# A change to a kernel

A Trainium2 kernel in Tile for eight cores. Each change is traced through the code before it is run; then its result is given, and at the end why.

## The inputs

From the reference program:

~~~python
kernel_name = 'mk_adaln_d1_jaxref_r8_a4953c'
~~~

The reference program's inputs, by name, type and shape, before any split over the cores:

~~~text
L0_attn_X: bfloat16 [32, 256, 128]
L0_attn_W_q: bfloat16 [256, 128]
L0_attn_W_k: bfloat16 [256, 128]
L0_attn_W_v: bfloat16 [256, 128]
L0_attn_W_o: bfloat16 [128, 256]
L0_attn_lambda_q1: bfloat16 [16, 8]
L0_attn_lambda_k1: bfloat16 [16, 8]
L0_attn_lambda_q2: bfloat16 [16, 8]
L0_attn_lambda_k2: bfloat16 [16, 8]
L0_attn_rms_scale: bfloat16 [16]
L0_ffn_router_w: bfloat16 [8, 128]
L0_ffn_router_b: bfloat16 [8]
L0_ffn_gate_w: bfloat16 [8, 512, 128]
L0_ffn_up_w: bfloat16 [8, 512, 128]
L0_ffn_down_w: bfloat16 [8, 128, 512]
L0_c: bfloat16 [32, 128]
L0_wmod: bfloat16 [128, 768]
~~~

## The kernel

This version passes the check below.

~~~python
import concourse.bass as bass
import concourse.tile as tile
from concourse import mybir
from concourse.masks import make_identity
F32 = mybir.dt.float32
BF16 = mybir.dt.bfloat16
ALU = mybir.AluOpType
AF = mybir.ActivationFunctionType
I32 = mybir.dt.int32
AX = mybir.AxisListType
def input_shard_spec():
    sh = ("core_a", "core_b", "hbm")
    return {
        "L0_attn_X": (sh, None, None),
        "L0_c": (sh, None),
    }
def kernel(tc, ins, outs):
    nc = tc.nc
    pe, dve, act, pool, sp = nc.tensor, nc.vector, nc.scalar, nc.gpsimd, nc.sync
    x_in = ins["L0_attn_X"]
    NT, NB, NE = 8, 4, 8
    with (
        tc.sbuf_pool(name="const", bufs=1) as cst,
        tc.sbuf_pool(name="work", bufs=2) as wk,
        tc.sbuf_pool(name="probs", bufs=2) as wp,
        tc.psum_pool(name="psc", bufs=2) as psc,
        tc.psum_pool(name="pac", bufs=1) as pac,
        tc.psum_pool(name="pgu", bufs=2) as pgu,
        tc.psum_pool(name="pms", bufs=1) as pms,
    ):
        def view(t, shape, dt):
            n = 1
            for d in shape[1:]:
                n *= d
            t = t[:] if dt == F32 else t[:].bitcast(dt)
            t = t[:shape[0], :n]
            if len(shape) == 3:
                t = t.rearrange("p (a b) -> p a b", b=shape[2])
            elif len(shape) == 4:
                t = t.rearrange("p (a b c) -> p a b c", b=shape[2], c=shape[3])
            return t
        def misc(shape, dt=F32):
            return view(pms.tile([128, 512], F32, name="ms", tag="ms"), shape, dt)
        def gbank(shape, dt=F32):
            return view(pgu.tile([128, 512], F32, name="gu", tag="gu"), shape, dt)
        def acbank(shape, dt=F32):
            return view(pac.tile([128, 512], F32, name="ac", tag="ac"), shape, dt)
        def sbank():
            return psc.tile([128, 2, 512], F32, name="sc", tag="sc")
        x_sb = cst.tile([128, NT, 128], BF16, name="x_sb")
        xv = x_in.rearrange("b (s p) d -> p (b s) d", p=128)
        wraw = cst.tile([128, 6, 128], BF16, name="wraw")
        c_sb = cst.tile([4, 128], BF16, name="c_sb")
        wmod = cst.tile([128, 768], BF16, name="wmod")
        def wload(eng, i, n):
            eng.dma_start(out=wraw[:, 2 * i:2 * i + 2, :], in_=ins[n].rearrange("(a p) d -> p a d", p=128))
        act.dma_start(out=c_sb[:], in_=ins["L0_c"][:, :])
        sp.dma_start(out=x_sb[:, 0:2, :], in_=xv[:, 0:2, :])
        act.dma_start(out=wmod[:], in_=ins["L0_wmod"][:, :])
        wload(sp, 1, "L0_attn_W_k")
        wload(sp, 0, "L0_attn_W_q")
        wload(sp, 2, "L0_attn_W_v")
        sp.dma_start(out=x_sb[:, 2:8, :], in_=xv[:, 2:8, :])
        lam_raw = cst.tile([128, 4, 128], BF16, name="lam_raw")
        for i, n in enumerate(["lambda_q1", "lambda_k1", "lambda_q2", "lambda_k2"]):
            sp.dma_start(out=lam_raw[:, i, :], in_=ins["L0_attn_" + n].rearrange("h d -> (h d)").partition_broadcast(128))
        wo_raw = cst.tile([128, 256], BF16, name="wo_raw")
        sp.dma_start(out=wo_raw[:], in_=ins["L0_attn_W_o"][:, :])
        rms_bc = cst.tile([128, 16], BF16, name="rms_bc")
        sp.dma_start(out=rms_bc[:], in_=ins["L0_attn_rms_scale"][:].partition_broadcast(128))
        rb_bc = cst.tile([128, 8], BF16, name="rb_bc")
        sp.dma_start(out=rb_bc[:], in_=ins["L0_ffn_router_b"][:].partition_broadcast(128))
        rw_raw = cst.tile([8, 128], BF16, name="rw_raw")
        sp.dma_start(out=rw_raw[:], in_=ins["L0_ffn_router_w"][:, :])
        guT = wp.tile([128, 2, 2, 4, 512], BF16, name="guT", tag="pb1")
        dT = wp.tile([128, 4, 2, 512], BF16, name="dT", tag="pb0")
        sp.dma_start_transpose(out=dT[:].rearrange("p c e f -> p c (e f)"), in_=ins["L0_ffn_down_w"].rearrange("e h f -> (e h) f"))
        for j, n in enumerate(("gate", "up")):
            sp.dma_start_transpose(out=guT[:, j].rearrange("p e r f -> p (e r f)").unsqueeze(1),
                                   in_=ins["L0_ffn_%s_w" % n].rearrange("e f h -> (e f) h"))
        act.preload_act_table_set("natural_log_exp_and_others")
        guW = cst.tile([128, 2, 2, 4, 512], BF16, name="guW")
        dW = cst.tile([128, 8, 4, 128], BF16, name="dW")
        ident = cst.tile([128, 128], BF16, name="ident")
        make_identity(nc, ident[:])
        epsb = cst.tile([128, 1], F32, name="epsb")
        dve.memset(epsb[:], 1e-5)
        maskq = cst.tile([128, 12], F32, name="maskq")
        dve.tensor_reduce(out=maskq[:], in_=ident[:, 1:97].rearrange("p (j d) -> p j d", d=8), axis=AX.X, op=ALU.add)
        onec = cst.tile([128, 1], F32, name="onec")
        dve.tensor_copy(out=onec[:], in_=ident[:, 0:1])
        pk4 = cst.tile([128, 32, 4], BF16, name="pk4")
        for i in range(4):
            dve.memset(pk4[:, :, i], float(16 ** i))
        pool.affine_select(out=pk4[:], in_=pk4[:], pattern=[[-4, 32], [-1, 4]], compare_op=ALU.is_equal, fill=0.0,
                           base=127, channel_multiplier=-1)
        pack = cst.tile([128, 32], BF16, name="pack")
        with nc.allow_low_precision(reason="one non-zero power of two per sum"):
            dve.tensor_reduce(out=pack[:], in_=pk4[:], axis=AX.X, op=ALU.add)
        tagc = cst.tile([128, 1], F32, name="tagc")
        for b2 in range(4):
            dve.memset(tagc[32 * b2:32 * b2 + 32, :], float(8 * (b2 % 2) * 0x1111))
        onesh = cst.tile([128, 3, 128], BF16, name="onesh")
        dve.memset(onesh[:, 0], 1.0)
        dve.memset(onesh[:, 1:3], 0.0)
        dve.memset(onesh[:, 1, 0:64], 1.0)
        dve.memset(onesh[:, 2, 64:128], 1.0)
        xlh = [cst.tile([128, 2, 2, 128], BF16, name="xlh%d" % i) for i in range(2)]
        for xx in xlh:
            dve.memset(xx[:], 0.0)
        bd16 = cst.tile([128, 16], F32, name="bd16")
        dve.tensor_reduce(out=bd16[:], in_=ident[:].rearrange("p (j d) -> p j d", d=8), axis=AX.X, op=ALU.add)
        bd = cst.tile([128, 128], BF16, name="bd")
        dve.tensor_copy(out=bd[:].rearrange("p (j d) -> p j d", d=8), in_=bd16[:].unsqueeze(2).to_broadcast([128, 16, 8]))
        ones = cst.tile([128, 128], BF16, name="ones")
        dve.memset(ones[:], 1.0)
        hn = cst.tile([128, 1], F32, name="hn")
        flag = cst.tile([1, 1], I32, name="flag")
        wT = cst.tile([128, 2, 256], BF16, name="wT")
        wqa = cst.tile([128, 3, 128], BF16, name="wqa")
        wka = cst.tile([128, 3, 128], BF16, name="wka")
        dve.memset(wka[:], 0.0)
        dve.memset(wqa[:], 0.0)
        wvT = cst.tile([128, 256], BF16, name="wvT")
        va = cst.tile([128, NT, 16, 17], BF16, name="va")
        pool.memset(va[:, :, :, 16], 1.0)
        mv1 = cst.tile([128, NT, 2], F32, name="mv1")
        rs1 = cst.tile([128, NT], F32, name="rs1")
        hT = cst.tile([128, NT * 128], BF16, name="hT")
        modT = cst.tile([128, 6, 4], F32, name="modT")
        def rstd_of(eng, out, var, scale=1.0):
            n = out.shape[-1]
            v = wk.tile([128, 32], F32, name="nv", tag="nv")[:, :n]
            y = wk.tile([128, 32], F32, name="ny", tag="ny")[:, :n]
            a = wk.tile([128, 32], F32, name="na", tag="na")[:, :n]
            eng.tensor_scalar(out=v, in0=var, scalar1=scale, scalar2=1e-5, op0=ALU.mult, op1=ALU.add)
            eng.tensor_scalar(out=y.bitcast(I32), in0=v.bitcast(I32), scalar1=-0.5, scalar2=1597463007.0, op0=ALU.mult, op1=ALU.add)
            for it in range(2):
                eng.tensor_tensor(out=a, in0=y, in1=y, op=ALU.mult)
                eng.scalar_tensor_tensor(out=a, in0=a, scalar=-0.5, in1=v, op0=ALU.mult, op1=ALU.mult)
                eng.scalar_tensor_tensor(out=out if it == 1 else y, in0=a, scalar=1.5, in1=y, op0=ALU.add, op1=ALU.mult)
        def ln1_stats(t0, t1, mv=None, rs=None):
            own = mv is None
            if own:
                mv, rs = mv1[:, t0:t1], rs1[:, t0:t1]
            for t in range(t0, t1):
                st = wk.tile([128, 6], F32, name="st", tag="st")
                dve.bn_stats(out=st[:], in_=x_sb[:, t, :])
                dve.bn_aggr(out=mv[:, t - t0, :], in_=st[:])
            if t0:
                rstd_of(dve, rs, mv[:, :, 1])
            else:
                act.activation(out=rs, in_=mv[:, :, 1], func=AF.Ln, bias=epsb[:])
                act.activation(out=rs, in_=rs, func=AF.Exp, scale=-0.5)
        xh1 = {}
        def ln1_xh(b):
            xh1[b] = wk.tile([128, 2, 128], BF16, name="xha", tag="xha")
            for k in range(2):
                t = 2 * b + k
                dve.tensor_scalar(out=xh1[b][:, k, :], in0=x_sb[:, t, :], scalar1=mv1[:, t, 0:1], scalar2=rs1[:, t:t + 1],
                                  op0=ALU.subtract, op1=ALU.mult)
        def ln1_hT(b):
            pt = misc([128, 2, 128], BF16)
            for k in range(2):
                pe.transpose(pt[:, k, :], xh1[b][:, k, :], ident[:])
            dve.tensor_scalar(out=hT[:, b * 256:(b + 1) * 256], in0=pt[:].rearrange("p a d -> p (a d)"),
                              scalar1=modT[:, 1, b:b + 1], scalar2=modT[:, 0, b:b + 1], op0=ALU.mult, op1=ALU.add)
        pt = misc([128, 4], BF16)
        pe.transpose(pt, c_sb[:], ident[0:4, 0:4])
        cT = cst.tile([128, 4], F32, name="cT")
        dve.tensor_copy(out=cT[:], in_=pt)
        ec = cst.tile([128, 4], F32, name="ec")
        act.activation(out=ec[:], in_=cT[:], func=AF.Exp, scale=-1.0)
        dve.tensor_scalar(out=ec[:], in0=ec[:], scalar1=1.0, scalar2=None, op0=ALU.add)
        dve.reciprocal(out=ec[:], in_=ec[:])
        scT = cst.tile([128, 4], BF16, name="scT")
        dve.tensor_tensor(out=scT[:], in0=ec[:], in1=cT[:], op=ALU.mult)
        ln1_stats(0, 2)
        ln1_xh(0)
        def load_w(i):
            pt = gbank([128, 256], BF16)
            for a in range(2):
                pe.transpose(pt[:, a * 128:(a + 1) * 128], wraw[:, 2 * i + a, :], ident[:])
            if i < 2:
                dst = (wqa, wka)[i]
                act.copy(out=dst[:, 0:2, 1:97], in_=pt[:, 0:192].rearrange("p (c r) -> p c r", r=96))
                dve.tensor_copy(out=dst[:, 2, 1:65], in_=pt[:, 192:256])
                act.copy(out=wT[:, i], in_=pt[:])
            else:
                dve.tensor_copy(out=wvT[:], in_=pt[:])
        load_w(1)
        load_w(0)
        pm = misc([128, 6, 4])
        for j in range(6):
            pe.matmul(pm[:, j, :], lhsT=wmod[:, j * 128:(j + 1) * 128], rhs=scT[:], start=True, stop=True)
        dve.tensor_copy(out=modT[:], in_=pm[:])
        modr = cst.tile([128, 2, 4], F32, name="modr")
        dve.tensor_copy(out=modr[:], in_=pm[:, 0:2, :])
        for j in (1, 4):
            dve.tensor_scalar(out=modT[:, j, :], in0=modT[:, j, :], scalar1=1.0, scalar2=None, op0=ALU.add)
        ln1_hT(0)
        kn = cst.tile([128, 3, NT * 128], BF16, name="kn")
        qz = [cst.tile([128, 32, 256], BF16, name="qz%d" % i) for i in range(2)]
        pool.memset(qz[1][:].rearrange("p a b -> p (a b)").bitcast(F32), 0.0)
        last_q = [None]
        qst = {}
        last_slot = [None]
        def qk(b, c):
            ts = slice(256 * b, 256 * b + 256)
            pk = gbank([128, 2, 256])
            pe.matmul(pk[:, 0], lhsT=wka[:, c], rhs=hT[:, ts], start=True, stop=True)
            pe.matmul(pk[:, 1], lhsT=wqa[:, c], rhs=hT[:, ts], start=True, stop=True)
            act.activation(out=kn[:, c, ts], in_=pk[:, 0], func=AF.Identity, bias=onec[:])
            if c == 0:
                qst[b] = wk.tile([128, 3, 256], BF16, name="qs", tag="qs", bufs=3)
            dve.tensor_copy(out=qst[b][:, c], in_=pk[:, 1])
        def q_slots(b):
            q, z = qst[b], qz[b % 2]
            for j in range(12):
                r = slice(1 + 8 * j, 9 + 8 * j)
                n = 3 if j < 8 else 2
                last_slot[0] = sp.dma_start(out=z[r, j:j + 12 * (n - 1) + 1:12, :], in_=q[r, 0:n, :])
        def q_slots0(c):
            q, z = qst[0], qz[0]
            for j in range(12 if c < 2 else 8):
                o, i = z[:, 12 * c + j], q[:, c]
                if j == 7:
                    pool.tensor_scalar(out=o, in0=i, scalar1=maskq[:, j:j + 1], scalar2=None, op0=ALU.mult)
                elif j in (2, 5, 10):
                    act.activation(out=o, in_=i, func=AF.Copy, scale=maskq[:, j:j + 1])
                else:
                    last_q[0] = dve.tensor_scalar(out=o, in0=i, scalar1=maskq[:, j:j + 1], scalar2=None, op0=ALU.mult)
        def vproj(t):
            pv = gbank([128, 256])
            pe.matmul(pv[:], lhsT=hT[:, t * 128:(t + 1) * 128], rhs=wvT[:], start=True, stop=True)
            act.copy(out=va[:, t, :, 0:16], in_=pv[:].rearrange("p (h d) -> p h d", d=16))
        x2 = cst.tile([128, NT, 128], F32, name="x2")
        y_sb = cst.tile([128, NT, 128], BF16, name="y_sb")
        of_all = {}
        ss_all = cst.tile([128, NB, 2, 16], F32, name="ss_all")
        sm_scale = 1.0 / (8.0 ** 0.5)
        probs = {}
        last_s = [None]
        last_mask = [None]
        def scores(b, qt):
            shape = [128, 32, 128] if qt == 0 else [128, 2, 32, 128]
            pb = wp.tile(shape, BF16, name="pb%d" % qt, tag="pb%d" % qt)
            probs[b, qt] = pb
            z = qz[b % 2]
            q0 = b * 256
            n = 4 if qt else 8
            for o in range(0, 32, n):
                ps = sbank()
                for a in range(2):
                    oa, kb = (o, a) if qt else (o + 4 * a, 0)
                    c = oa // 12
                    pe.matmul(ps[:, a, :].rearrange("p (n q) -> p n q", q=128), lhsT=kn[:, c, q0 + 128 * kb:q0 + 128 * kb + 128],
                              rhs=z[:, oa:oa + 4, 128 * qt:128 * qt + 128], start=True, stop=True)
                if qt:
                    dst, dg = pb[:, :, o:o + 4, :], pb[:, 1, o:o + 4, :]
                else:
                    dst = dg = pb[:, o:o + 8, :]
                last_s[0] = act.activation(out=dst.rearrange("p k n q -> p k (n q)") if qt else dst.rearrange("p (a n) q -> p a (n q)", a=2),
                               in_=ps[:], func=AF.Exp, scale=sm_scale)
                last_mask[0] = pool.affine_select(out=dg, in_=dg, pattern=[[0, n], [1, 128]], compare_op=ALU.is_ge,
                                   fill=0.0, base=0, channel_multiplier=-1)
                yield
        def av(b, qt):
            pb = probs[b, qt]
            rc = wk.tile([128, 2, 16], F32, name="rc", tag="rc")
            o1 = wk.tile([128, 2, 16, 16], F32, name="o1", tag="o1")
            for i in range(2):
                ac = view(pac.tile([128, 512], F32, name="ac", tag="ac"), [128, 16, 17], F32)
                for h in range(16):
                    for kb in range(1 + qt):
                        p = pb[:, kb, 2 * h + i, :] if qt else pb[:, 2 * h + i, :]
                        pe.matmul(ac[:, h, :], lhsT=p, rhs=va[:, 2 * b + kb, h, :], start=(kb == 0), stop=(kb == qt))
                dve.reciprocal(out=rc[:, i], in_=ac[:, :, 16])
                if i == 1:
                    dve.tensor_tensor(out=rc[:, 1], in0=rc[:, 1], in1=consts[1][:], op=ALU.mult)
                dve.tensor_tensor(out=o1[:, i], in0=ac[:, :, 0:16], in1=rc[:, i].unsqueeze(2).to_broadcast([128, 16, 16]), op=ALU.mult)
                yield
            if qt == 0:
                of_all[b] = wk.tile([128, 2, 16, 16], F32, name="of", tag="of")
            of = of_all[b][:, qt]
            pool.tensor_tensor(out=of, in0=o1[:, 0], in1=o1[:, 1], op=ALU.add)
            sq = wk.tile([128, 16, 16], F32, name="sq", tag="sq")
            pool.tensor_tensor(out=sq[:], in0=of, in1=of, op=ALU.mult)
            dve.tensor_reduce(out=ss_all[:, b, qt], in_=sq[:], axis=AX.X, op=ALU.add)
            yield
        consts = []
        routed = {}
        def post(b, qs):
            n, q0 = len(qs), qs[0]
            qsl = slice(q0, q0 + n)
            ss = ss_all[:, b, qsl].rearrange("p t h -> p (t h)")
            rstd_of(dve, ss, ss, 1.0 / 16)
            ob = wk.tile([128, n, 16, 16], BF16, name="ob", tag="ob%d" % n)
            dve.tensor_tensor(out=ob[:], in0=of_all[b][:, qsl], in1=ss_all[:, b, qsl].unsqueeze(3).to_broadcast([128, n, 16, 16]), op=ALU.mult)
            obf = ob[:].rearrange("p t h d -> p (t h d)")
            yield
            pt = misc([128, 2 * n, 128], BF16)
            for a in range(2 * n):
                pe.transpose(pt[:, a, :], obf[:, a * 128:(a + 1) * 128], ident[:])
            oT = wk.tile([128, 2 * n, 128], BF16, name="oT", tag="oT%d" % n)
            dve.tensor_copy(out=oT[:], in_=pt)
            yield
            pa = misc([128, n, 128])
            for k in range(n):
                for a in range(2):
                    pe.matmul(pa[:, k, :], lhsT=oT[:, 2 * k + a, :], rhs=consts[2][:, b, a, :], start=(a == 0), stop=False)
                pe.matmul(pa[:, k, :], lhsT=ident[:], rhs=x_sb[:, 2 * b + q0 + k, :], start=False, stop=True)
            act.copy(out=x2[:, 2 * b + q0:2 * b + q0 + n, :], in_=pa)
            mv = wk.tile([128, n, 2], F32, name="mv", tag="mv%d" % n)
            for k in range(n):
                st = wk.tile([128, 6], F32, name="st", tag="st")
                dve.bn_stats(out=st[:], in_=pa[:, k, :])
                dve.bn_aggr(out=mv[:, k, :], in_=st[:])
            rs = wk.tile([128, n], F32, name="rs", tag="rs%d" % n)
            rstd_of(dve, rs[:], mv[:, :, 1])
            yield
            xh = wk.tile([128, n, 128], BF16, name="xh", tag="xh%d" % n)
            pt = misc([128, n, 128], BF16)
            for k in range(n):
                dve.tensor_scalar(out=xh[:, k, :], in0=x2[:, 2 * b + q0 + k, :], scalar1=mv[:, k, 0:1], scalar2=rs[:, k:k + 1],
                                  op0=ALU.subtract, op1=ALU.mult)
                pe.transpose(pt[:, k, :], xh[:, k, :], ident[:])
            xl = consts[7][b % 2]
            for m in range(2):
                r = slice(64 * m, 64 * m + 64)
                dve.tensor_scalar(out=xl[r, qsl, m, :], in0=pt[r], scalar1=modT[r, 4, b:b + 1],
                                  scalar2=modT[r, 3, b:b + 1], op0=ALU.mult, op1=ALU.add)
            yield
            pr = misc([128, n, 8])
            for k in range(n):
                for m in range(2):
                    pe.matmul(pr[:, k, :], lhsT=xl[:, q0 + k, m, :], rhs=consts[3][:], start=(m == 0), stop=(m == 1))
            lg = wk.tile([128, n, 8], F32, name="lg", tag="lg%d" % n)
            dve.tensor_tensor(out=lg[:], in0=pr[:], in1=rb_bc[:].unsqueeze(1).to_broadcast([128, n, 8]), op=ALU.add)
            mx = wk.tile([128, n, 8], F32, name="mx", tag="mx%d" % n)
            ix = wk.tile([128, n, 8], mybir.dt.uint32, name="ix", tag="ix%d" % n)
            for k in range(n):
                dve.max(out=mx[:, k, :], in_=lg[:, k, :])
                dve.max_index(out=ix[:, k, :], in_max=mx[:, k, :], in_values=lg[:, k, :])
            eb = wk.tile([128, n, 2], F32, name="eb", tag="eb%d" % n)
            dve.tensor_copy(out=eb[:], in_=ix[:, :, 0:2])
            rt = wk.tile([128, n, 2, 32], BF16, name="rt", tag="rt%d" % n)
            dve.tensor_tensor(out=rt[:], in0=consts[4][:].unsqueeze(1).unsqueeze(1).to_broadcast([128, n, 2, 32]),
                              in1=eb[:].unsqueeze(3).to_broadcast([128, n, 2, 32]), op=ALU.mult)
            yield
            ptg = misc([128, 3, n, 32])
            pe.matmul(ptg[:, 0], lhsT=consts[6][:, 0], rhs=rt[:, :, 0, :], start=True, stop=True)
            pe.matmul(ptg[:, 1], lhsT=consts[6][:, 0], rhs=rt[:, :, 1, :], start=True, stop=True)
            for j in range(2):
                pe.matmul(ptg[:, 2], lhsT=consts[6][:, 1 + j], rhs=rt[:, :, j, :], start=(j == 0), stop=(j == 1))
            tags = wk.tile([128, 3, n, 32], mybir.dt.uint16, name="tags", tag="tags%d" % n, bufs=3)
            dve.tensor_scalar(out=tags[:], in0=ptg[:], scalar1=consts[5][:], scalar2=None, op0=ALU.add)
            gw = wk.tile([128, n, 2], F32, name="gw", tag="gw%d" % n, bufs=3)
            ed = wk.tile([128, n], F32, name="ed", tag="ed%d" % n)
            dve.tensor_tensor(out=ed[:], in0=mx[:, :, 0], in1=mx[:, :, 1], op=ALU.subtract)
            act.activation(out=ed[:], in_=ed[:], func=AF.Tanh, scale=0.5)
            hs = 0.5 if b >= LAST else 0.25
            for k in range(2):
                dve.tensor_scalar(out=gw[:, :, k], in0=ed[:], scalar1=(1 - 2 * k) * hs, scalar2=hs, op0=ALU.mult, op1=ALU.add)
            for k in range(n):
                routed[b, q0 + k] = xl, tags[:, :, k, :], gw[:, k, :]
            yield
        LAST = 2
        def ffn(b, q):
            xl, tags, gw = routed[b, q]
            hh = wk.tile([128, 8, 2, 64], BF16, name="hh", tag="hh")
            if b >= LAST:
                for k in range(2):
                    gu = sbank()
                    for j in range(2):
                        for m in range(2):
                            pe.matmul_sparse(gu[:, j, :], lhsT=xl[:, q, m, :], tags=tags[:, k, :], rhs=guW[:, m, j],
                                             start=(m == 0), stop=(m == 1))
                    eg = wk.tile([128, 256], F32, name="eg", tag="eg")[:].bitcast(BF16)
                    act.activation(out=eg, in_=gu[:, 0, :], func=AF.Silu)
                    dve.scalar_tensor_tensor(out=hh[:, :, k, :], in0=eg.rearrange("p (m f) -> p m f", f=64),
                                             scalar=gw[:, k:k + 1], in1=gu[:, 1, :].rearrange("p (m f) -> p m f", f=64),
                                             op0=ALU.mult, op1=ALU.mult)
                    yield
                yield from down(b, q, hh, tags)
                return
            for k in range(2):
                for hf in range(2):
                    fs = slice(256 * hf, 256 * hf + 256)
                    gu = gbank([128, 2, 256])
                    for j in range(2):
                        for m in range(2):
                            pe.matmul_sparse(gu[:, j, :], lhsT=xl[:, q, m, :], tags=tags[:, k, :], rhs=guW[:, m, j, :, fs],
                                             start=(m == 0), stop=(m == 1))
                    eg = wk.tile([128, 256], F32, name="eg", tag="eg")
                    act.activation(out=eg[:], in_=gu[:, 0, :], func=AF.Tanh, scale=0.5)
                    sg = wk.tile([128, 256], F32, name="sg", tag="sg")
                    dve.scalar_tensor_tensor(out=sg[:], in0=eg[:], scalar=1.0, in1=gu[:, 0, :], op0=ALU.add, op1=ALU.mult)
                    dve.scalar_tensor_tensor(out=hh[:, 4 * hf:4 * hf + 4, k, :], in0=sg[:].rearrange("p (m f) -> p m f", f=64),
                                             scalar=gw[:, k:k + 1], in1=gu[:, 1, :].rearrange("p (m f) -> p m f", f=64),
                                             op0=ALU.mult, op1=ALU.mult)
                    yield
            yield from down(b, q, hh, tags)
        def ffn_of(b, q):
            g = ffn(b, q)
            while True:
                with tc.issue_after(last_s[0].ins):
                    try:
                        next(g)
                    except StopIteration:
                        return
                yield
        def down(b, q, hh, tags):
            t = 2 * b + q
            hT2 = wk.tile([128, 8, 128], BF16, name="hT2", tag="hT2")
            bank = misc if b < LAST else acbank
            ph = bank([128, 8, 128], BF16)
            for m in range(8):
                pe.transpose(ph[:, m, :], hh[:, m].rearrange("p a b -> p (a b)"), ident[:])
            act.copy(out=hT2[:, 0:4, :], in_=ph[:, 0:4, :])
            dve.tensor_copy(out=hT2[:, 4:8, :], in_=ph[:, 4:8, :])
            yield
            py = bank([128, 128])
            for m in range(8):
                pe.matmul_sparse(py[:], lhsT=hT2[:, m, :], tags=tags[:, 2, :], rhs=dW[:, m], start=(m == 0), stop=(m == 7))
            tf = wk.tile([128, 128], F32, name="tf", tag="tf")
            dve.tensor_tensor(out=tf[:], in0=py[:], in1=consts[0][:, 1, b, :], op=ALU.mult)
            pool.tensor_tensor(out=y_sb[:, t, :], in0=tf[:], in1=x2[:, t, :], op=ALU.add)
            yield
        def qkv_units(b):
            ln1_xh(b)
            ln1_hT(b)
            yield
            for c in range(3):
                qk(b, c)
                yield
                if c < 2:
                    vproj(2 * b + c)
                    yield
        def weave(front, n_front, back, n_back, start=0):
            done = 0
            for i in range(n_front):
                next(front, None)
                want = n_back * max(0, i + 1 - start) // (n_front - start)
                while done < want:
                    next(back, None)
                    done += 1
            for _ in front:
                pass
            for _ in back:
                pass
        def modulation_bound():
            ms = wk.tile([128, 2, 4], BF16, name="ms", tag="msq", bufs=1)
            dve.tensor_tensor(out=ms[:], in0=modr[:], in1=modr[:], op=ALU.mult)
            pt = misc([128, 2, 4])
            pe.matmul(pt, lhsT=ones[:], rhs=ms[:], start=True, stop=True)
            mm = wk.tile([128, 2], F32, name="mm", tag="mm", bufs=1)
            dve.tensor_reduce(out=mm[:], in_=pt, axis=AX.X, op=ALU.max)
            dve.tensor_scalar(out=hn[:], in0=mm[:, 1:2], scalar1=2856.0, scalar2=142.8, op0=ALU.mult, op1=ALU.add)
            dve.scalar_tensor_tensor(out=hn[:], in0=mm[:, 0:1], scalar=17.0, in1=hn[:], op0=ALU.mult, op1=ALU.add)
            dve.tensor_tensor(out=hn[:], in0=hn[:], in1=hn[:], op=ALU.mult)
            dve.tensor_tensor(out=hn[:], in0=hn[:], in1=hn[:], op=ALU.mult)
        def score_bound():
            pg = sbank()
            for i in range(2):
                for a in range(2):
                    r = wT[:, i, 128 * a:128 * a + 128]
                    pe.matmul(pg[:, i, 128 * a:128 * a + 128], lhsT=r, rhs=r, start=True, stop=True)
            g = wk.tile([128, 4, 128], BF16, name="gram", tag="gram", bufs=1)
            for i in range(2):
                dve.tensor_tensor(out=g[:, 2 * i:2 * i + 2], in0=pg[:, i, 0:256].rearrange("p (a r) -> p a r", r=128),
                                  in1=bd[:].unsqueeze(1).to_broadcast([128, 2, 128]), op=ALU.mult)
            pn = sbank()
            sq = wk.tile([128, 2, 128], BF16, name="gsq", tag="gsq", bufs=1)
            rw = wk.tile([128, 2], F32, name="rw", tag="rw", bufs=1)
            for a in range(2):
                pe.matmul(pn[:, 0, 128 * a:128 * a + 128], lhsT=g[:, a], rhs=g[:, 2 + a], start=True, stop=True)
            for a in range(2):
                act.activation(out=sq[:, a], in_=pn[:, 0, 128 * a:128 * a + 128], func=AF.Square, accum_out=rw[:, a:a + 1])
            rwb = wk.tile([128, 2], BF16, name="rwb", tag="rwb", bufs=1)
            dve.tensor_copy(out=rwb[:], in_=rw[:])
            pe.matmul(pn[:, 1, 0:2], lhsT=bd[:], rhs=rwb[:], start=True, stop=True)
            un = wk.tile([128, 2], BF16, name="un", tag="un", bufs=1)
            dve.tensor_scalar(out=un[:], in0=pn[:, 1, 0:2], scalar1=hn[:], scalar2=2.025e9, op0=ALU.mult, op1=ALU.is_ge)
            pe.matmul(pn[0:1, 1, 2:4], lhsT=ones[:, 0:1], rhs=un[:], start=True, stop=True)
            with nc.allow_low_precision(reason="sum of small integers"):
                return dve.tensor_reduce(out=flag[:], in_=pn[0:1, 1, 2:4], axis=AX.X, op=ALU.add)
        def row_max():
            z = qz[1]
            for b in range(NB):
                if b == 0:
                    qb, kb_ = qst[0], kn[:, :, 0:256]
                else:
                    mvb = gtile([128, 2, 2], F32, "mvb")
                    rsb = gtile([128, 2], F32, "rsb")
                    ln1_stats(2 * b, 2 * b + 2, mvb[:], rsb[:])
                    xb = wk.tile([128, 2, 128], BF16, name="xha", tag="xha")
                    for k in range(2):
                        dve.tensor_scalar(out=xb[:, k, :], in0=x_sb[:, 2 * b + k, :], scalar1=mvb[:, k, 0:1], scalar2=rsb[:, k:k + 1],
                                          op0=ALU.subtract, op1=ALU.mult)
                    hb = wk.tile([128, 2, 128], BF16, name="xha", tag="xha")[:].rearrange("p a d -> p (a d)")
                    pt = misc([128, 2, 128], BF16)
                    for k in range(2):
                        pe.transpose(pt[:, k, :], xb[:, k, :], ident[:])
                    dve.tensor_scalar(out=hb, in0=pt[:].rearrange("p a d -> p (a d)"), scalar1=modT[:, 1, b:b + 1],
                                      scalar2=modT[:, 0, b:b + 1], op0=ALU.mult, op1=ALU.add)
                    qb, kt = [wk.tile([128, 3, 256], BF16, name="qs", tag="qs", bufs=3) for _ in range(2)]
                    for c in range(3):
                        pk = gbank([128, 2, 256])
                        pe.matmul(pk[:, 0], lhsT=wka[:, c], rhs=hb, start=True, stop=True)
                        pe.matmul(pk[:, 1], lhsT=wqa[:, c], rhs=hb, start=True, stop=True)
                        dve.tensor_copy(out=kt[:, c], in_=pk[:, 0])
                        dve.tensor_copy(out=qb[:, c], in_=pk[:, 1])
                    kb_ = kt[:]
                q0 = b * 256
                for c in range(3):
                    n = 12 if c < 2 else 8
                    dve.tensor_tensor(out=z[:, 12 * c:12 * c + n, :], in0=qb[:, c].unsqueeze(1).to_broadcast([128, n, 256]),
                                      in1=maskq[:, 0:n].unsqueeze(2).to_broadcast([128, n, 256]), op=ALU.mult)
                for qt in range(2):
                    mrow = gtile([128, 32], F32, "mrow")
                    for o in range(0, 32, 4):
                        ps = sbank()[:].rearrange("p a (n k) -> p a n k", k=128)
                        for k in range(4):
                            for kb in range(1 + qt):
                                pe.matmul(ps[:, kb, k], lhsT=z[:, o + k, 128 * qt:128 * qt + 128],
                                          rhs=kb_[:, o // 12, 128 * kb:128 * kb + 128], start=True, stop=True)
                        dve.tensor_tensor(out=ps[:, qt], in0=ps[:, qt], in1=cmask[:].unsqueeze(1).to_broadcast([128, 4, 128]), op=ALU.add)
                        if qt:
                            dve.tensor_reduce(out=mrow[:, o:o + 4], in_=ps.rearrange("p a n k -> p n a k"), axis=AX.XY, op=ALU.max)
                        else:
                            dve.tensor_reduce(out=mrow[:, o:o + 4], in_=ps[:, 0], axis=AX.X, op=ALU.max)
                    mneg = gtile([128, 32], BF16, "mneg")
                    dve.tensor_scalar(out=mneg[:], in0=mrow[:], scalar1=-1.0, scalar2=None, op0=ALU.mult)
                    if b == 0:
                        for o in range(0, 32, 4):
                            pr = misc([1, 4, 128])
                            for k in range(4):
                                pe.matmul(pr[:, k], lhsT=mneg[:, o + k:o + k + 1], rhs=ident[:], start=True, stop=True)
                            dve.tensor_copy(out=qz[0][0:1, o:o + 4, 128 * qt:128 * qt + 128], in_=pr)
                        continue
                    pt = misc([32, 128], BF16)
                    pe.transpose(pt, mneg[:], ident[:])
                    dve.tensor_copy(out=nm[:, q0 + 128 * qt:q0 + 128 * qt + 128], in_=pt)
        def max_row(b):
            if b == 1:
                sp.dma_start(out=nm_d[:, :], in_=nm[:])
            sp.dma_start(out=qz[b % 2][0:1, :, :], in_=nm_d[:, 256 * b:256 * b + 256].unsqueeze(0))
        def late_constants():
            scTb = cst.tile([128, 4, 128], BF16, name="scTb")
            dve.tensor_copy(out=scTb[:], in_=scT[:].unsqueeze(2).to_broadcast([128, 4, 128]))
            gbc = cst.tile([128, 2, 4, 128], F32, name="gbc")
            for gi, j in ((0, 2), (1, 5)):
                pgv = misc([128, 4, 128])
                for b in range(4):
                    pe.matmul(pgv[:, b, :], lhsT=scTb[:, b, :], rhs=wmod[:, j * 128:(j + 1) * 128], start=True, stop=True)
                ta = wk.tile([128, 2, 16, 16], F32, name="o1", tag="o1")[:].rearrange("p a b c -> p (a b c)").rearrange("p (b d) -> p b d", d=128)
                tb = wk.tile([128, 2, 16, 16], F32, name="o1", tag="o1")[:].rearrange("p a b c -> p (a b c)").rearrange("p (b d) -> p b d", d=128)
                act.activation(out=ta, in_=pgv, func=AF.Abs, scale=2.0)
                dve.tensor_scalar(out=tb, in0=pgv, scalar1=0.0, scalar2=0.5, op0=ALU.is_ge, op1=ALU.subtract)
                dve.scalar_tensor_tensor(out=gbc[:, gi], in0=ta, scalar=0.5, in1=tb, op0=ALU.max, op1=ALU.mult)
            lp = cst.tile([128, 2, 16, 8], F32, name="lp")
            lrv = lam_raw[:].rearrange("p (i k) (h d) -> p i k h d", k=2, d=8)
            dve.tensor_tensor(out=lp[:], in0=lrv[:, :, 0], in1=lrv[:, :, 1], op=ALU.mult)
            ls = cst.tile([128, 2, 16], F32, name="ls")
            dve.tensor_reduce(out=ls[:], in_=lp[:], axis=AX.X, op=ALU.add)
            le = cst.tile([128, 2, 16], F32, name="le")
            act.activation(out=le[:], in_=ls[:], func=AF.Exp)
            nlam = cst.tile([128, 16], F32, name="nlam")
            dve.scalar_tensor_tensor(out=nlam[:], in0=le[:, 1], scalar=-0.8, in1=le[:, 0], op0=ALU.add, op1=ALU.subtract)
            rms2 = cst.tile([128, 16], F32, name="rms2")
            dve.tensor_scalar(out=rms2[:], in0=rms_bc[:], scalar1=0.2, scalar2=None, op0=ALU.mult)
            wo_s = cst.tile([128, 16, 16], BF16, name="wo_s")
            dve.tensor_tensor(out=wo_s[:], in0=wo_raw[:].rearrange("p (h d) -> p h d", d=16),
                              in1=rms2[:].unsqueeze(1).to_broadcast([128, 16, 16]), op=ALU.mult)
            woT = cst.tile([128, NB, 2, 128], BF16, name="woT")
            pt = misc([128, 2, 128], BF16)
            wo_f = wo_s[:].rearrange("p h d -> p (h d)")
            for a in range(2):
                pe.transpose(pt[:, a, :], wo_f[:, a * 128:(a + 1) * 128], ident[:])
            for b in range(NB):
                dve.tensor_tensor(out=woT[:, b], in0=pt[:], in1=gbc[:, 0, b, :].unsqueeze(1).to_broadcast([128, 2, 128]), op=ALU.mult)
            pt = misc([128, 8], BF16)
            pe.transpose(pt[:], rw_raw[:], ident[0:8, 0:8])
            rwT = cst.tile([128, 8], BF16, name="rwT")
            dve.tensor_copy(out=rwT[:], in_=pt[:])
            return gbc, nlam, woT, rwT, pack, tagc, onesh, xlh
        def late():
            with tc.issue_after(flagged.ins):
                consts.extend(late_constants())
            yield
        def one(f, *a):
            f(*a)
            yield
        def permute_weights():
            with tc.issue_after(last_slot[0].ins):
                for b2 in range(2):
                    for eh in range(2):
                        dp = slice(64 * b2 + 32 * eh, 64 * b2 + 32 * eh + 32)
                        dwv = dW[dp].rearrange("p (c m) r h -> p c m (r h)", m=2)
                        for m in range(2):
                            spn = slice(64 * m + 32 * b2, 64 * m + 32 * b2 + 32)
                            sp.dma_start(out=dwv[:, :, m, :], in_=dT[spn, :, eh, :])
                            sp.dma_start(out=guW[dp, m].rearrange("p j r f -> p j (r f)"), in_=guT[spn, :, eh].rearrange("p j r f -> p j (r f)"))
            yield
        def startup():
            with tc.issue_after(flagged.ins):
                load_w(2)
                vproj(0)
                vproj(1)
            yield
            with tc.issue_after(flagged.ins):
                ln1_stats(2, 8)
            yield
        ov = outs[0].rearrange("(r b) (s p) d -> p r b s d", r=8, p=128)
        sent = [0]
        def gather(b, qs):
            n, q0 = len(qs), qs[0]
            every = cst.tile([128, 8, n * 128], BF16, name="every%d" % sent[0])
            sent[0] += 1
            mine = y_sb[:, 2 * b + q0:2 * b + q0 + n, :].rearrange("p t d -> p (t d)")
            with (
                tc.issue_after(last_s[0].ins),
                tc.collective(replica_groups=[list(range(8))], shared_outs=[every[:]], sems=1) as cc,
            ):
                (recv,) = cc.sems
                inc = cc.remote_dma_broadcast_einops(every[:], mine, remote_sem=recv, repeat="R p f -> S p R f")
                cc.wait_inc(recv, inc, acquire=[every[:]])
            for k in range(n):
                sp.dma_start(out=ov[:, :, b, q0 + k, :], in_=every[:, :, k * 128:(k + 1) * 128])
            yield
        nm = cst.tile([32, NT * 128], BF16, name="nm")
        pool.memset(nm[:], 0.0)
        nm_d = nc.dram_tensor("nm_d", [32, NT * 128], BF16)
        cmask = cst.tile([128, 128], BF16, name="cmask")
        pool.memset(cmask[:], 0.0)
        pool.affine_select(out=cmask[:], in_=cmask[:], pattern=[[-1, 128]], compare_op=ALU.is_ge, fill=-3.0e38,
                           base=0, channel_multiplier=1)
        def gtile(shape, dt, name):
            return wk.tile(shape, dt, name=name, tag=name, bufs=1)
        modulation_bound()
        flagged = score_bound()
        for c in range(3):
            qk(0, c)
            q_slots0(c)
        unsafe = nc.values_load(flag[:], engines=[mybir.EngineType.PE, mybir.EngineType.DVE], min_val=0, max_val=256)
        with tc.If(unsafe > 0):
            row_max()
        T = 17.0
        plan = []
        def at(gen, *times):
            plan.append((gen, list(times)))
        def spread(t0, dt, n):
            return [t0 + dt * k for k in range(n)]
        at(startup(), 1.0, 1.5)
        at(late(), 5.0)
        for b in range(1, NB):
            at(qkv_units(b), *spread((2.0, 7.0, 12.0)[b - 1], 0.8, 6))
        at(one(q_slots, 1), 6.1)
        at(one(max_row, 1), 6.1)
        at(permute_weights(), 6.2)
        at(one(lambda: tc.hold_ready_signals([list(range(8))], last_mask[0].ins)), 16.0)
        for b in range(2, NB):
            at(one(q_slots, b), (b - 1) * T + 0.01)
            at(one(max_row, b), (b - 1) * T + 0.01)
        POST = (0.0, 2.6, 4.2, 7.4, 9.4, 11.6)
        for b in range(NB):
            sb = b * T
            dt = T / 12
            at(scores(b, 0), *spread(sb, dt, 4))
            at(scores(b, 1), *spread(sb + 4 * dt, dt, 8))
            at(av(b, 0), *spread(sb + 4 * dt + 2.0, 1.5, 3))
            at(av(b, 1), *spread(sb + T + 0.5, 1.5, 3))
            if b < NB - 1:
                p0 = sb + T + 5.5
                at(post(b, (0, 1)), *[p0 + x for x in POST])
                f0 = p0 + 13.0
                ft = (f0, f0 + 4.0) if b < LAST else (f0 + 3.0, f0 + 4.0)
            else:
                ft = []
                for q, p0 in ((0, sb + 4 * dt + 6.5), (1, sb + T + 3.6)):
                    at(post(b, (q,)), *[p0 + (0.8, 0.5)[q] * x for x in POST])
                ft = [sb + T + 6.0, sb + T + 12.0]
            if b < NB - 1:
                at(one(lambda b=b: list(gather(b, (0, 1)))), ft[1] + 7.0)
            else:
                for q in range(2):
                    at(gather(b, (q,)), ft[q] + 7.0)
            for q in range(2):
                at(ffn_of(b, q), *(spread(ft[q], 1.0, 4) + [ft[q] + 5.0, ft[q] + 6.0]))
        events = sorted((t, i) for i, (_, times) in enumerate(plan) for t in times)
        for _, i in events:
            next(plan[i][0], None)
        for gen, _ in plan:
            for _ in gen:
                pass
~~~

## The check

Each version is built for the chip and then run in the instruction-level simulator with its race detector on. The run must end, and the outputs must be finite and agree with the reference within bounds. A version can fail by a data race, a semaphore race, a deadlock, NaN or inf, wrong values, a read of memory that it has not written, or a refusal by the build. The simulator fills memory that was never written with NaN and refuses most reads of bytes that still belong to an earlier tile. Tile gives a tile its slot at its first write; tiles of one tag take their slots in the order in which the code first writes them, while other ready work may be reordered; a deadlock over slots is found when the kernel is built.

## Change 1, to the kernel above

~~~diff
--- before.py
+++ after.py
@@ -242,6 +242,7 @@
         probs = {}
         last_s = [None]
         last_mask = [None]
+        last_pe = [None]
         def scores(b, qt):
             shape = [128, 32, 128] if qt == 0 else [128, 2, 32, 128]
             pb = wp.tile(shape, BF16, name="pb%d" % qt, tag="pb%d" % qt)
@@ -254,7 +255,7 @@
                 for a in range(2):
                     oa, kb = (o, a) if qt else (o + 4 * a, 0)
                     c = oa // 12
-                    pe.matmul(ps[:, a, :].rearrange("p (n q) -> p n q", q=128), lhsT=kn[:, c, q0 + 128 * kb:q0 + 128 * kb + 128],
+                    last_pe[0] = pe.matmul(ps[:, a, :].rearrange("p (n q) -> p n q", q=128), lhsT=kn[:, c, q0 + 128 * kb:q0 + 128 * kb + 128],
                               rhs=z[:, oa:oa + 4, 128 * qt:128 * qt + 128], start=True, stop=True)
                 if qt:
                     dst, dg = pb[:, :, o:o + 4, :], pb[:, 1, o:o + 4, :]
@@ -401,10 +402,9 @@
                                              op0=ALU.mult, op1=ALU.mult)
                     yield
             yield from down(b, q, hh, tags)
-        def ffn_of(b, q):
-            g = ffn(b, q)
+        def behind(g):
             while True:
-                with tc.issue_after(last_s[0].ins):
+                with tc.issue_after(last_s[0].ins), tc.issue_after(last_pe[0].ins):
                     try:
                         next(g)
                     except StopIteration:
@@ -605,12 +605,15 @@
             yield
         def startup():
             with tc.issue_after(flagged.ins):
+                ln1_stats(2, 4)
+            yield
+            with tc.issue_after(flagged.ins):
                 load_w(2)
                 vproj(0)
                 vproj(1)
             yield
             with tc.issue_after(flagged.ins):
-                ln1_stats(2, 8)
+                ln1_stats(4, 8)
             yield
         ov = outs[0].rearrange("(r b) (s p) d -> p r b s d", r=8, p=128)
         sent = [0]
@@ -652,10 +655,10 @@
             plan.append((gen, list(times)))
         def spread(t0, dt, n):
             return [t0 + dt * k for k in range(n)]
-        at(startup(), 1.0, 1.5)
+        at(startup(), 0.1, 3.0, 3.5)
         at(late(), 5.0)
         for b in range(1, NB):
-            at(qkv_units(b), *spread((2.0, 7.0, 12.0)[b - 1], 0.8, 6))
+            at(qkv_units(b), *spread((0.2, 7.0, 12.0)[b - 1], (0.5, 0.8, 0.8)[b - 1], 6))
         at(one(q_slots, 1), 6.1)
         at(one(max_row, 1), 6.1)
         at(permute_weights(), 6.2)
@@ -669,8 +672,8 @@
             dt = T / 12
             at(scores(b, 0), *spread(sb, dt, 4))
             at(scores(b, 1), *spread(sb + 4 * dt, dt, 8))
-            at(av(b, 0), *spread(sb + 4 * dt + 2.0, 1.5, 3))
-            at(av(b, 1), *spread(sb + T + 0.5, 1.5, 3))
+            at(behind(av(b, 0)), *spread(sb + 4 * dt + 2.0, 1.5, 3))
+            at(behind(av(b, 1)), *spread(sb + T + 0.5, 1.5, 3))
             if b < NB - 1:
                 p0 = sb + T + 5.5
                 at(post(b, (0, 1)), *[p0 + x for x in POST])
@@ -687,7 +690,7 @@
                 for q in range(2):
                     at(gather(b, (q,)), ft[q] + 7.0)
             for q in range(2):
-                at(ffn_of(b, q), *(spread(ft[q], 1.0, 4) + [ft[q] + 5.0, ft[q] + 6.0]))
+                at(behind(ffn(b, q)), *(spread(ft[q], 1.0, 4) + [ft[q] + 5.0, ft[q] + 6.0]))
         events = sorted((t, i) for i, (_, times) in enumerate(plan) for t in times)
         for _, i in events:
             next(plan[i][0], None)
~~~

### Trace

1. The diff, hunk by hunk.
 - A list `last_pe = [None]` is added; it holds a Python reference only.
 - In `scores`, the `pe.matmul` result is stored in `last_pe[0]`; operands, the "sc" tag and the banks stay.
 - `ffn_of(b, q)` becomes `behind(g)`, which steps a passed generator under two `tc.issue_after` blocks, one on the last score activation (ACT) and one on the last score matmul (PE).
 - `startup` goes from two stages to three: `ln1_stats(2, 4)`; then `load_w(2)`, `vproj(0)`, `vproj(1)`; then `ln1_stats(4, 8)`. It touches `mv1`, `rs1`, `wvT`, `va`, the "gu" banks and tags "st", "nv", "ny", "na".
 - The plan times of `startup` become 0.1, 3.0, 3.5, and those of `qkv_units(1)` start at 0.2 with step 0.5.
 - Both `av` generators are wrapped in `behind`.
 - The `ffn` generators are wrapped in `behind` instead of `ffn_of`.

2. The `last_pe` reference. `with tc.issue_after(last_s[0].ins), tc.issue_after(last_pe[0].ins):` needs both to be set. The events are sorted by `(t, i)`. The first is `scores(0, 0)` at t = 0.0, which runs o = 0 with a = 0, 1, stores the second matmul, then stores the activation. The first wrapped generator is `av(0, 0)` at 4 × 17/12 + 2.0 = 7.67. Neither reference is None by then.

3. Could the new NoSync edges close a cycle? An edge runs from an instruction already traced to one traced later on the same engine. At 7.67 the last score matmul is that of event 5 × 1.417 = 7.08, the second trip of `scores(0, 1)`. Its dependences are `kn`, `qz[0]` and an "sc" slot freed by an earlier activation, and none of these waits on `av(0, 0)`. Later, `scores(1, 0)` first writes "pb0" at 17.0. With bufs=2 that tag holds `dT`, `probs[0,0]`, then `probs[1,0]`, which needs a slot freed by one of these two; `dT` is read by `permute_weights` at 6.2. The "pb0" of b = 2 at 34.0 again needs a freed slot; the readers of `probs[0,0]` are traced by 10.67. For "pb1", `scores(2, 1)` at 39.67 needs a freed slot too, and `av(0, 1)` is traced at 17.5 to 20.5. The new edges point forward in traced order, and so do the slot waits looked at above, so no cycle appears among these.

4. The `behind` loop itself. It calls `next(g)` inside the `with`, returns on StopIteration, and yields once per step. `av` has three yields (two in the `i` loop, one at the end) and is given three times. The count agrees, and the closing drain loop takes the StopIteration.

5. Is the split of the statistics in order? At 0.1, `ln1_stats(2, 4)` sets `mv, rs = mv1[:, 2:4], rs1[:, 2:4]`, fills t = 2, 3 at indices 0, 1, and takes the `if t0` branch through `rstd_of` with n = 2. At 0.2, `ln1_xh(1)` reads `mv1[:, 2]`, `mv1[:, 3]` and `rs1[:, 2:4]`, all written one event earlier. `ln1_stats(4, 8)` runs at 3.5, and its readers start with `qkv_units(2)` at 7.0. The moved statistics are covered.

6. The events of `qkv_units(1)`. `spread(0.2, 0.5, 6)` gives 0.2, 0.7, 1.2, 1.7, 2.2, 2.7. By its yields:
 - 0.2: `ln1_xh(1)`, `ln1_hT(1)`.
 - 0.7: `qk(1, 0)`.
 - 1.2: `vproj(2)`.
 - 1.7: `qk(1, 1)`.
 - 2.2: `vproj(3)`.
 - 2.7: `qk(1, 2)`.
 `hT[:, 256:512]` is written at 0.2 and read from 0.7 on. `wka` and `wqa` are written before the plan by `load_w(1)` and `load_w(0)`.

7. Who writes the other operand of `vproj`? The matmul is `pe.matmul(pv[:], lhsT=hT[:, t * 128:(t + 1) * 128], rhs=wvT[:], start=True, stop=True)`. The writers of `wvT`: the line `wvT = cst.tile([128, 256], BF16, name="wvT")` only makes the tile, and no memset follows it, unlike `wka` and `wqa`. The only write is in `load_w`, `else: dve.tensor_copy(out=wvT[:], in_=pt[:])`, reached for i = 2 alone. `load_w(2)` is called only in `startup`, now in its second stage.

8. At what event does that stage run? `at(startup(), 0.1, 3.0, 3.5)`: the first `next` at 0.1 runs up to the first `yield`, only `ln1_stats(2, 4)`. The second, at 3.0, runs `load_w(2)`. The full order is therefore 0.0 scores, 0.1 statistics, 0.2, 0.7, 1.2 `vproj(2)`, 1.417 scores, 1.7, 2.2 `vproj(3)`, 2.7, 2.833 scores, 3.0 `load_w(2)`. Before the change `load_w(2)` ran at 1.0 and `vproj(2)` at 2.0 + 2 × 0.8 = 3.6.

9. Can the scheduler turn this round? Dependences come from the traced access order. At the time `vproj(2)` is traced, `wvT` has no earlier writer, so no read-after-write edge exists; the later copy at 3.0 is a write after that read. Any edge between them puts the copy behind the matmul. `cst` has bufs=1, and a tile gets its slot at its first write, so at this read `wvT` has not been given one. Nothing can put valid weights under the matmul, on any schedule. The read covers all 128 × 256 BF16 elements.

10. What follows were the read let through? `va[:, 2]` and `va[:, 3]` would take NaN through `act.copy`, and `av(1, ...)` would spread it to the outputs of block 1. That comes after the unwritten read, which is met first.

11. The remaining places. `vproj(0)` and `vproj(1)` at 3.0 precede `av(0, 0)` at 7.67, their first reader. `q_slots(1)` at 6.1 reads `qst[1]`, complete at 2.7. "qs" has bufs=3, so `qst[2]` at 7.8 takes a third slot. "xha" with bufs=2 holds blocks 0 and 1. `consts` is filled at 5.0, before `consts[1]` is read at 9.17.

12. Weighing. The new edges and the split statistics hold. The one fault found is certain on every schedule: `vproj(2)` and `vproj(3)` are traced before the sole write of `wvT`. The forecast is a failure by a read of memory never written, ahead of the NaN it would breed.

Verdict before the run: it reads memory that it has not written, or goes out of bounds (chance of passing: 3 in 100).

### Result

The version read memory that it had not written, or went out of bounds.

~~~text
concourse.bass_interp.WorkerFailure: Worker process crashed during simulation: 1 (exit code 1), 2 (exit code 1), 3 (exit code 1), 4 (exit code 1), 5 (exit code 1), 6 (exit code 1), 7 (exit code 1), 8 (exit code 1)
Worker 1 raised RuntimeError: Attempt to read data for sbuf tensor wvT_193 (id: 37) accessed memory that's uninitialized
(The other workers' errors are in this exception's `raised`, and on stderr.)
~~~

## Trying a fix

Steps 7 to 9 found this fault: `wvT_193` is the tile `wvT`, read by `vproj(2)` at 1.2 before `load_w(2)` at 3.0. The repair traces `load_w(2)` in the 0.1 stage, ahead of every `vproj`, and keeps all plan times.

~~~diff
--- before.py
+++ after.py
@@ -607,7 +607,7 @@
             with tc.issue_after(flagged.ins):
                 ln1_stats(2, 4)
+                load_w(2)
             yield
             with tc.issue_after(flagged.ins):
-                load_w(2)
                 vproj(0)
                 vproj(1)
~~~

The copy into `wvT` is traced at 0.1, so `vproj(2)`, `vproj(3)`, `vproj(0)` and `vproj(1)` all depend on it. The moved call takes one "gu" bank, released by its copy. "xha" and "qs" keep their counts, and the new edges still point forward. A later fault hidden by the early stop remains possible, but the recount of `hT`, `mv1`, `rs1` and `va` shows none. Chance of passing: 90 in 100.

The patched version passed the check.

The run confirms that writing `wvT` at 0.1, before every `vproj`, clears the fault; the patched version was not run on a chip. The patch cures it by making the true dependence from the copy to each `vproj`; beside that it only moves the call's "gu" bank earlier in the order of that tag. It gives up only the change's placing of `load_w(2)` at 3.0 beside `vproj(0)`. Another place is before the plan, beside `load_w(1)` and `load_w(0)` (not run). The pass proves no other hunk of the change by itself.

## Why change 1 failed

The deciding rule comes from Tile's tracing of accesses in program order: a read traced before any write gets no edge from that write, and the later copy can only be ordered behind it. In the earlier kernel `load_w(2)` at 1.0 came before `vproj(2)` at 3.6.

A chip would be harmed: by the code the matmul would multiply by whatever bytes lay there, and the values of block 1 would be wrong (not run).

The trace in hindsight. The forecast was right, and steps 7 and 8 decided it.

Step 11 miscounts two tags. `row_max()` is traced under `tc.If` before the plan and makes six more tiles each of "qs" and "xha", so "xha" does not hold blocks 0 and 1 together, and `qst[2]` is not the third tile of "qs". This does not touch the verdict.

Step 10, on NaN in `va[:, 2]` and `va[:, 3]`, was not run, since the read is refused first. The patched version keeps the `behind` edges and the split statistics, so its pass bears out the conclusions of steps 3 and 5 for the simulator with all hunks together. The trace named no second fault, and none appeared.

To carry over. When a change moves units of work earlier or later in a traced schedule, list every operand they read or write and check that each read still has the writes it needs traced before it. Here `vproj(2)` moved from 3.6 to 1.2 and `load_w(2)` from 1.0 to 3.0, and only the two moves together put the read ahead of the write.
